# A change to a kernel

A Trainium2 kernel in Tile. Each change is traced through the code before it is run; then its result is given, and at the end why.

## The inputs

From the reference program:

~~~python
kernel_name = 'mk_seq_preln_d2_jaxref_r8_b7c2e4'
~~~

The reference program's inputs, by name, type and shape:

~~~text
L0_attn_x: float32 [8, 1024, 128]
L0_attn_Wq: float32 [256, 128]
L0_attn_Wkv_down: float32 [64, 128]
L0_attn_Wk_up: float32 [256, 64]
L0_attn_Wv_up: float32 [256, 64]
L0_attn_Wo: float32 [128, 256]
L0_ffn_gate_w: float32 [14, 128]
L0_ffn_w1: float32 [14, 128, 256]
L0_ffn_b1: float32 [14, 256]
L0_ffn_w2: float32 [14, 256, 128]
L0_ffn_b2: float32 [14, 128]
L1_attn_Wq: float32 [128, 128]
L1_attn_Wk: float32 [128, 128]
L1_attn_Wv: float32 [128, 128]
L1_attn_Wo: float32 [128, 128]
L1_ffn_router_w: float32 [8, 128]
L1_ffn_W1: float32 [8, 128, 512]
L1_ffn_b1: float32 [8, 512]
L1_ffn_W2: float32 [8, 512, 128]
L1_ffn_b2: float32 [8, 128]
~~~

## The kernel

This version passes the check below. Parts that the changes do not touch are left out, as marked.

~~~python
from contextlib import ExitStack
from types import SimpleNamespace
import concourse.bass as bass
import concourse.tile as tile
from concourse import mybir
from concourse._compat import with_exitstack
F32 = mybir.dt.float32
BF16 = mybir.dt.bfloat16
U32 = mybir.dt.uint32
AF = mybir.ActivationFunctionType
ALU = mybir.AluOpType
AX = mybir.AxisListType
PSUM = bass.MemoryType.PSUM
P = 128
NB = 8
T = 1024
D = 128
CPB = T // P
NCHUNK = NB * CPB
# ... lines 20 to 36 left out
SUB = 64
LOW = 3e38
PAIR = 2
NPAIR = NCHUNK // PAIR
FEPS = 1e-6
E1, F1 = 8, 512
K1 = F1 // P
CAP1 = 1280
STEPS1 = 29
UNIT = 16
BLK = 512
CPK = BLK // P
NBLK = NB * T // BLK
NT1 = NB * T // TW0 + E1 - 1
NT1_MAIN = 36
ROWS1 = E1 * REG0 + TW0
RW1 = 2 * D + 1
L_W1, L_W2, L_B1, L_B2 = 0, F1, F1 + K1 * D, F1 + K1 * D + K1
L_END = L_B2 + D
C_ID, C_CAUS, C_LOW, C_BD, C_HM, C_I14, C_I8, C_SCAN = 0, 128, 264, 392, 536, 540, 554, 562
C_SEL = 192
C_E0 = 626
C_TW = C_E0 + E0
C_J = C_TW + CAP0 // TW0
C_TOK = C_J + NT0
C_END = C_TOK + NCHUNK
@with_exitstack
def tile_two_layers(
    ctx: ExitStack,
    tc: tile.TileContext,
    x, wq, wkd, wku, wvu, wo0, gate, blob0,
    wq1, wkv1, wo1, router, blob1, consts, out,
):
    nc = tc.nc
    keep = ctx.enter_context(tc.tile_pool(name="keep", bufs=1))
    stat = ctx.enter_context(tc.tile_pool(name="stat", bufs=2))
    xs = []
    for b in range(NB):
        xb = keep.tile([P, CPB, D], F32, name=f"x{b}", tag=f"x{b}")
        xs.append(xb)
    for b in range(2):
        nc.sync.dma_start(out=xs[b], in_=x[b].rearrange("(c p) d -> p c d", p=P))
    cst = keep.tile([P, C_END], F32, name="cst")
    nc.scalar.dma_start(out=cst, in_=consts)
    ident = cst[:, C_ID:C_ID + P]
    causal = cst[:, C_CAUS:C_CAUS + SUB]
    below = cst[:, C_LOW:C_LOW + P]
    blockdiag = cst[:, C_BD:C_BD + H1 * VW]
    headmask = cst[:, C_HM:C_HM + 4]
    select = cst[:, C_SEL:C_SEL + 8 * VW]
    scanmask = cst[:, C_SCAN:C_SCAN + NCHUNK]
    ones = keep.tile([P, P], F32, name="ones")
# ... lines 89 to 94 stand in the diff
    def expert_tables(tab, psum, ptag, counts, ne, nt):
        tot = psum.tile([P, ne], F32, name="tot", tag=ptag)
        nc.tensor.matmul(tot, lhsT=ones, rhs=counts, start=True, stop=True)
        per = CAP0 // TW0
        grid = tab.tile([P, ne, per], F32, name="grid")
        nc.vector.tensor_tensor(
            grid, tot.unsqueeze(2).to_broadcast([P, ne, per]),
            cst[:, C_TW:C_TW + per].unsqueeze(1).to_broadcast([P, ne, per]), ALU.is_gt,
        )
        tiles = tab.tile([P, ne], F32, name="tiles")
        nc.vector.tensor_reduce(tiles, grid, AX.X, ALU.add)
        upto = tab.tile([P, ne], F32, name="upto")
        nc.vector.tensor_tensor_scan(upto, ones[:, :ne], tiles, 0.0, ALU.mult, ALU.add)
        base = tab.tile([P, ne], F32, name="base")
        nc.vector.scalar_tensor_tensor(base, upto, float(-TW0), tot, ALU.mult, ALU.add)
        lead = tab.tile([P, ne + 1], F32, name="lead")
        nc.vector.memset(lead[:, ne:], float(ne * REG0))
        nc.vector.tensor_tensor(lead[:, :ne], base, cst[:, C_E0:C_E0 + ne], ALU.add)
        hop = tab.tile([P, ne], F32, name="hop")
        nc.vector.tensor_tensor(hop, lead[:, 1:], lead[:, :ne], ALU.subtract)
        j = cst[:, C_TOK:C_TOK + 1]
        past, hops = (tab.tile([P, ne], F32, name=name) for name in ("past", "hops"))
        nc.vector.tensor_scalar(past, upto, j, None, ALU.is_le)
        nc.vector.tensor_tensor(hops, past, hop, ALU.mult)
        both = tab.tile([P, 2], F32, name="both")
        nc.vector.tensor_reduce(both[:, 0:1], hops, AX.X, ALU.add)
        nc.vector.scalar_tensor_tensor(both[:, 0:1], j, float(TW0), both[:, 0:1], ALU.mult, ALU.add)
        nc.vector.tensor_scalar(both[:, 0:1], both[:, 0:1], lead[:, 0:1], float(ne * REG0), ALU.add, ALU.min)
        nc.vector.tensor_reduce(both[:, 1:2], past, AX.X, ALU.add)
        nc.vector.tensor_scalar(both[:, 1:2], both[:, 1:2], float(ne - 1), None, ALU.min)
        ps = psum.tile([1, 2, P], F32, name="both_t", tag=ptag)
        for i in range(2):
            nc.tensor.transpose(ps[:, i, :], both[:, i:i + 1], ident)
        row_j, exp_j = (tab.tile([1, nt], mybir.dt.int32, name=name) for name in ("row_j", "exp_j"))
        nc.vector.tensor_copy(row_j, ps[:, 0, :nt])
        nc.vector.tensor_copy(exp_j, ps[:, 1, :nt])
        return SimpleNamespace(exp_j=exp_j, row_j=row_j, base=base, tot=tot, upto=upto)
    def looked_up(table, nt, engine, top):
        held = {}
        def value(j):
            if j not in held:
                n = min(6, nt - j)
                _, values = nc.values_load_multi_w_load_instructions(
                    table[0:1, j:j + n], engines=[engine], min_val=0, max_val=top,
                    skip_runtime_bounds_check_because="the table is clamped where it is made",
# ... lines 140 to 157 left out
    with ExitStack() as ph:
        wts = ph.enter_context(tc.tile_pool(name="a_w", bufs=1))
        work = ph.enter_context(tc.tile_pool(name="a_work", bufs=2))
        stat0 = ph.enter_context(tc.tile_pool(name="a_stat", bufs=2))
        sc = ph.enter_context(tc.tile_pool(name="a_sc", bufs=3, space=PSUM))
        big = ph.enter_context(tc.tile_pool(name="a_big", bufs=3, space=PSUM))
# ... lines 164 to 184 left out
        def load_rest():
# ... lines 186 to 190 left out
            pinned(
# ... lines 192 to 195 left out
                in_=nil.unsqueeze(1).to_broadcast([P, E0, TI0 * D]),
# ... lines 197 to 201 left out
            pinned(
                nc.gpsimd.dma_start,
                out=rows_out[NT0_MAIN * TW0:, :].rearrange("(j p i) d -> p j (i d)", p=P, i=TI0),
                in_=nil.unsqueeze(1).to_broadcast([P, NT0 - NT0_MAIN, TI0 * D]),
# ... lines 206 to 208 left out
        def bank(shape=(P, BLK), name="big"):
            return big.tile(list(shape), F32, name=name, tag="big")
        class Norm:
            def __init__(self, b, c0, n, xn, xt):
                self.b, self.c0, self.n, self.xn, self.xt = b, c0, n, xn, xt
                self.off = stat0.tile([P, n], F32, name=f"off{n}", bufs=3)
                self.st = stat0.tile([P, n, 6], F32, name=f"bnst{n}", bufs=2)
            def stats(self, i, n=2):
                for j in range(i, i + n):
                    nc.vector.bn_stats(self.st[:, j, :], xs[self.b][:, self.c0 + j, :])
                for j in range(i, i + n):
                    nc.vector.bn_aggr(mvs[self.b][:, self.c0 + j, :], self.st[:, j, :])
            def power(self):
                cs = slice(self.c0, self.c0 + self.n)
                ve = stat0.tile([P, self.n], F32, name=f"ve{self.n}")
                nc.vector.tensor_scalar(ve, mvs[self.b][:, cs, 1], LN_EPS, None, ALU.add)
                pinned(nc.gpsimd.tensor_tensor, rstds[self.b][:, cs], ve, mhalf[:, :self.n], ALU.pow)
            def offset(self):
                cs = slice(self.c0, self.c0 + self.n)
                nc.vector.scalar_tensor_tensor(
                    self.off, mvs[self.b][:, cs, 0], -1.0, rstds[self.b][:, cs], ALU.mult, ALU.mult
                )
            def scaled(self, i, shared=False):
                for j in (i, i + 1):
                    c = self.c0 + j
# ... lines 234 to 243 left out
            def turned(self, i, n=CPK):
                tp = bank((P, n, P), "tp")
                for j in range(n):
                    nc.tensor.transpose(tp[:, j, :], self.xn[:, self.c0 + i + j, :], ident)
                c = self.c0 + i
                nc.scalar.copy(self.xt[:, c * P:(c + n) * P], tp.rearrange("p c t -> p (c t)"))
        def combined_weights():
            ps = bank((P, 2, 8 * HD0), "lat")
# ... lines 252 to 254 left out
        def values(b, c2):
            ps = bank((P, 2, 8 * HD0), "val")
# ... lines 257 to 264 left out
        def project(n, of_k, h):
# ... lines 266 to 270 left out
            cols = slice(h * BLK, (h + 1) * BLK)
            ps = bank(name="prj")
            nc.tensor.matmul(ps, lhsT=w[:, g * P:(g + 1) * P], rhs=xT[b][:, cols], start=True, stop=True)
            nc.scalar.copy(dst[n][:, cols], ps)
        def largest(n, qc, kb, hp, pools=(big, big)):
# ... lines 276 to 278 left out
            for h, pool in zip((2 * hp, 2 * hp + 1), pools):
                r = slice(32 * h, 32 * h + 32)
                ps = pool.tile([P, BLK], F32, name="big" if pool is big else "st")
                nc.tensor.matmul(
                    ps, lhsT=qTs[n][r, qc * P:(qc + 1) * P], rhs=kTs[n][r, kb * BLK:(kb + 1) * BLK],
# ... lines 284 to 291 left out
        def spread_rows():
            n, qb, nm = spreading.pop(0)
            ps = bank(name="nmt")
# ... lines 295 to 301 left out
            for i in range(3):
                for h in range(4):
                    row = 32 * h + i
                    nc.sync.dma_start(
                        out=nbs[n][row:row + 1, qb * BLK:(qb + 1) * BLK].rearrange("o (c t) -> o c t", c=CPK),
                        in_=parts[i][CPK * h:CPK * (h + 1), :],
                    )
        def scores(n, qb, kc, heads, e):
            cols = slice(qb * BLK, (qb + 1) * BLK)
            for h, pool in heads:
                r = slice(32 * h, 32 * h + 32)
                r3 = slice(32 * h, 32 * h + 3)
                st = pool.tile([P, BLK], F32, name="st" if pool is sc else "big")
# ... lines 315 to 320 left out
        def weigh(n, qb, kc, e, den, half=None):
            b, g = divmod(n, 2)
            key = (n, qb, den)
            if kc == (1 if den else 0):
                vds[key] = pvd.tile([P, BLK], F32, name="den" if den else "num")
            cols = slice(0, BLK) if half is None else slice(half * BLK // 2, (half + 1) * BLK // 2)
            for h in range(4):
                c0 = (4 * g + h) * HD0
                nc.tensor.matmul(
                    vds[key][32 * h:32 * h + 32, cols],
                    lhsT=ones[:, :HD0] if den else vs[b][:, kc, c0:c0 + HD0], rhs=e[:, h, cols],
                    start=kc == (1 if den else 0), stop=kc == CPB - 1 and half != 0,
                )
        def settle(n, qb, pieces):
# ... lines 335 to 338 left out
            s = work.tile([P, BLK], F32, name="dens", bufs=1)
            nc.scalar.copy(s, vds.pop((n, qb, True)))
            w = BLK // pieces
            def divide(i):
                cols = slice(i * w, (i + 1) * w)
                nc.vector.reciprocal(s[:, cols], s[:, cols])
                pinned(
                    nc.gpsimd.tensor_tensor,
                    out_b[:, g, qb * BLK + i * w:qb * BLK + (i + 1) * w], top[:, cols], s[:, cols], ALU.mult,
                )
            return [lambda i=i: divide(i) for i in range(pieces)]
        def numerator(n, qb):
            s = work.tile([P, BLK], F32, name="nums", bufs=1)
            nc.scalar.copy(s, vds.pop((n, qb, False)))
            tops.append(s)
        moving = []
# ... lines 355 to 357 left out
        class Finish:
            def __init__(self, b, c0, n):
                self.b, self.c0, self.n = b, c0, n
                self.shape = [P, n, E0]
                self.flat = "p c e -> p (c e)"
            def project(self, i, n=CPK):
                b, c0 = self.b, self.c0 + i
                ps = bank((P, n, D), "op")
                for j in range(n):
                    c = c0 + j
# ... lines 368 to 372 left out
                xv = xs[b][:, c0:c0 + n, :]
                nc.vector.tensor_tensor(xv, ps, xv, ALU.add)
            def norm(self):
# ... lines 376 to 380 left out
                return Norm(b, self.c0, self.n, self.xn, xT[b])
            def tile(self, name, shape=None, **kw):
                return stat0.tile([P, CPB, *(shape or self.shape)[2:]], F32, name=name, **kw)[:, :self.n]
            def logits(self):
                lg = bank(self.shape, "lg")
                for j in range(self.n):
                    c = self.c0 + j
                    nc.tensor.matmul(
                        lg[:, j, :], lhsT=xT[self.b][:, c * P:(c + 1) * P], rhs=gate_sb, start=True, stop=True
                    )
                mx = self.tile("mx", [P, self.n])
                nc.vector.tensor_reduce(mx, lg, AX.X, ALU.max)
                self.pr = self.tile("pr")
                nc.vector.tensor_tensor(
                    self.pr, lg, mx.unsqueeze(2).to_broadcast(self.shape), ALU.subtract
                )
            def exponentials(self):
                self.ex = self.tile("ex")
                nc.scalar.activation(self.ex, self.pr, AF.Exp)
            def indices(self):
                return cst[:, C_I14:C_I14 + E0].unsqueeze(1).to_broadcast(self.shape)
            def choose(self, k, cand):
                fi = chosen[:, k, self.b, self.c0:self.c0 + self.n]
                nc.vector.tensor_reduce(fi, cand, AX.X, ALU.min)
                oh = self.tile(f"oh{k}_", bufs=2 - k)
                nc.vector.tensor_tensor(oh, cand, fi.unsqueeze(2).to_broadcast(self.shape), ALU.is_equal)
                return oh
            def first(self):
                cand = self.tile("cand")
                nc.vector.scalar_tensor_tensor(cand, self.pr, 0.0, self.indices(), ALU.is_lt, ALU.max)
                self.oh1 = self.choose(0, cand)
            def second(self):
                rest = self.tile("rest", bufs=1)
                nc.vector.scalar_tensor_tensor(rest, self.oh1, -LOW, self.pr, ALU.mult, ALU.add)
# ... lines 415 to 417 left out
            def third(self):
                cand = self.tile("cand")
                nc.vector.tensor_tensor(
                    cand, self.rest, self.top2.unsqueeze(2).to_broadcast(self.shape), ALU.is_lt
# ... lines 422 to 429 left out
            def softmax(self):
                self.p1, self.p2 = (self.tile(name, [P, self.n]) for name in ("p1", "p2"))
                nc.vector.tensor_reduce(self.p1, self.ex, AX.X, ALU.add)
                nc.vector.reciprocal(self.p1, self.p1)
                nc.vector.tensor_tensor(self.p2, self.e2, self.p1, ALU.mult)
            def weights(self):
# ... lines 436 to 439 left out
                for k, p in enumerate((self.p1, self.p2)):
                    nc.vector.tensor_tensor(shares[:, k, self.b, self.c0:self.c0 + self.n], p, s, ALU.mult)
# ... lines 442 to 462 left out
            def rank(self):
                ps = bank([P, E0, self.n], "rk")
# ... lines 465 to 467 left out
                nc.tensor.matmul(
                    ps.rearrange("p e c -> p (e c)"), lhsT=ones, rhs=self.ahead, start=False, stop=True
# ... lines 470 to 475 left out
            def places(self):
                n, b, c0 = self.n, self.b, self.c0
                ats = [stat0.tile([P, CPB], U32, name=f"at{k}") for k in range(2)]
                for k in range(2):
                    mine = ranks[:, k, b, c0:c0 + n]
                    nc.vector.tensor_reduce(mine, self.picks[k], AX.X, ALU.add)
                    to = self.tile("to", [P, n])
                    nc.vector.scalar_tensor_tensor(
                        to, chosen[:, k, b, c0:c0 + n], float(UNIT * REG0), mine, ALU.mult, ALU.add
# ... lines 485 to 487 left out
                def move(j, k):
                    ins = nc.gpsimd.indirect_dma_start(
                        out=rows_in, out_offset=bass.IndirectOffsetOnAxis(ap=ats[k][:, j:j + 1], axis=0),
                        in_=xn[:, c0 + j, :], in_offset=None,
# ... lines 492 to 496 left out
                moving.extend(lambda j=j, k=k: move(j, k) for k in range(2) for j in range(n))
            def choice(self):
                return [
                    self.logits, self.first, self.exponentials, self.second, self.third, self.fourth,
                    self.exponential2, self.count, self.rank, self.places, self.softmax, self.weights,
# ... lines 502 to 513 left out
        norms = [Norm(0, c0, CPK, xn, xT[0]) for c0 in (0, CPK)]
# ... lines 515 to 518 left out
        for f in norms:
            f.offset()
# ... lines 521 to 532 left out
        beside = [norm.offset, lambda: project(0, False, 1), lambda: norm.scaled(0), lambda: norm.scaled(2)]
# ... lines 534 to 541 left out
        for j in range(LEAD):
# ... lines 543 to 547 left out
            if j % 2:
                for _ in range(2):
# ... lines 550 to 556 left out
        def normalised(h0, norm, stats, power, offset, scaled, turned):
# ... lines 558 to 560 left out
            at(h0 + offset, lambda: norm[0].offset())
# ... lines 562 to 609 left out
        for n, qb in blocks:
            for kc in range(CPB):
                for hp in range(2):
                    quiet = h + LEAD >= STEPS
                    if hp == 0:
                        e = work.tile([P, 4, BLK], F32, name="e", bufs=4)
# ... lines 616 to 634 left out
                    for _ in range(2 if quiet else h % 2):
                        if dividing:
                            dividing.pop(0)()
                    if kc % 2 == 1 and hp == 1:
                        for i in range(4):
                            if not quiet:
                                pinned(nc.gpsimd.tensor_tensor, first[:, i, :], first[:, i, :], e[:, i, :], ALU.add)
                            elif h < STEPS - 1:
                                nc.vector.tensor_tensor(first[:, i, :], first[:, i, :], e[:, i, :], ALU.add)
                    if hp == 1:
                        weighing = (n, qb, kc, e)
                        if kc % 2 == 0:
                            first = e
                        else:
                            summing = (n, qb, kc, first)
                    if moving and (quiet or h % 4 == 2):
                        moving.pop(0)()
# ... lines 652 to 659 left out
        weigh(n, qb, CPB - 2, first, den=True)
# ... lines 661 to 664 left out
        s = work.tile([P, BLK], F32, name="dens", bufs=1)
        num, den = (vds.pop((n, qb, d)) for d in (False, True))
        for i in range(CPK + 1):
            if i < CPK:
                cols = slice(i * P, (i + 1) * P)
                nc.vector.reciprocal(s[:, cols], den[:, cols])
                nc.vector.tensor_tensor(
                    outs[NB - 1, 0][:, n % 2, qb * BLK + i * P:qb * BLK + (i + 1) * P], num[:, cols], s[:, cols],
# ... lines 673 to 678 left out
        norm.offset()
# ... lines 680 to 684 left out
        for piece in f.choice():
            piece()
            if piece == f.exponential2:
                nc.scalar.activation(stat0.tile([P, 1], F32, name="unread0"), ones[:, :1], AF.Gelu)
        for piece in moving:
            piece()
    wts1 = ctx.enter_context(tc.tile_pool(name="c_w", bufs=1, side="right"))
# ... lines 692 to 694 left out
    router_sb = wts1.tile([P, E1], F32, name="router_sb")
# ... lines 696 to 698 left out
    restart1 = wts1.tile([P, E1, CPB + 1], F32, name="restart1")
    vas = [wts1.tile([P, PAIR * H1, 2, 16], F32, name=f"va{i}") for i in range(4)]
    nil1 = wts1.tile([P, TI0, RW1], F32, name="nil1")
    counts1 = keep.tile([P, E1], F32, name="counts1")
# ... lines 703 to 707 left out
    def load_layer1():
# ... lines 709 to 711 left out
        nc.sync.dma_start(out=router_sb, in_=router)
# ... lines 713 to 731 left out
    def warm():
        row = wts1.tile([P, D], F32, name="unread")
# ... lines 734 to 741 left out
    def tiles0(ph, first, last):
        work = ph.enter_context(tc.tile_pool(name="b_work", bufs=2, reuse_waits="tile"))
# ... lines 744 to 746 left out
        if first == 0:
# ... lines 748 to 761 left out
        def stage(j):
            e = expert_of(j)
            t = work.tile([P, 1, B_END], F32, name="wt", bufs=4)
            ins = nc.vector.tensor_copy(t, blob[:, bass.ds(e, 1), :]).ins
            if j == 0:
                behind(ins, last_move[0], mybir.DependencyClass.Sync)
            return t[:, 0, :]
# ... lines 769 to 784 left out
        def output0(j, t, w, g):
            ps = py_ps.tile([P, TI0, D], F32, name="py")
# ... lines 787 to 793 left out
            nc.vector.tensor_tensor(
                y, ps, w[:, B_B2:B_B2 + D].unsqueeze(1).to_broadcast([P, TI0, D]), ALU.add
# ... lines 796 to 801 left out
        def places():
            half = NB // 2 * CPB
            shape = [P, half, E0]
            for b in range(0, NB, NB // 2):
                for k in range(2):
                    bs = slice(b, b + NB // 2)
                    pick = work.tile(shape, F32, name="pick", bufs=1)
                    of_expert = chosen[:, k, bs, :].rearrange("p b c -> p (b c)").unsqueeze(2).to_broadcast(shape)
                    yield lambda: nc.vector.tensor_tensor(
                        pick, of_expert, cst[:, C_I14:C_I14 + E0].unsqueeze(1).to_broadcast(shape), ALU.is_equal
                    )
                    yield lambda: nc.vector.tensor_tensor(
                        pick, pick, tables0.base.unsqueeze(1).to_broadcast(shape), ALU.mult
# ... lines 815 to 825 left out
        ):
            placing = places() if first == 0 else iter(())
            made, ahead = [], [fetch(j) for j in range(first, min(first + 4, last))]
            weights = [stage(j) for j in range(first, first + 2)]
            t = ahead.pop(0)
            ready = [(t, turn(t))]
            for j in range(first, last):
                if j + 4 < last:
                    ahead.append(fetch(j + 4))
                if j + 2 < last:
                    weights.append(stage(j + 2))
# ... lines 837 to 863 left out
    pv = keep.tile([P, E1, NCHUNK], F32, name="pv")
    late = ctx.enter_context(tc.tile_pool(name="late", bufs=1))
    blob_1 = late.tile([P, E1, L_END], F32, name="blob_1")
    where1 = late.tile([P, NCHUNK], U32, name="where1")
    with ExitStack() as ph:
        work = ph.enter_context(tc.tile_pool(name="c_work", bufs=2))
        pa = ph.enter_context(tc.tile_pool(name="c_pa", bufs=4, space=PSUM))
        stat1 = ph.enter_context(tc.tile_pool(name="c_stat", bufs=2))
        pk = ph.enter_context(tc.tile_pool(name="c_pk", bufs=1, space=PSUM))
        pm = ph.enter_context(tc.tile_pool(name="c_pm", bufs=3, space=PSUM))
# ... lines 874 to 876 left out
        PPB = CPB // PAIR
        TP = PAIR * P
        gots, accs, norms, xns, xTs, qks, qms, kks, ams = ({} for _ in range(9))
        states, oTs, os_, atts, rows, xT2s = ({} for _ in range(6))
        def at_pair(p):
            b, i = divmod(p, PPB)
            return b, slice(PAIR * i, PAIR * i + PAIR)
        def tokens_of(p):
            b, cs = at_pair(p)
            return rows[b][:, cs, D:2 * D]
        def stats(p):
            x1 = tokens_of(p)
            st = stat1.tile([P, PAIR, 6], F32, name="bnst1")
            mv = stat1.tile([P, PAIR, 2], F32, name="mv1", bufs=6)
# ... lines 891 to 893 left out
            ve = stat1.tile([P, PAIR], F32, name="ve1")
            nc.vector.tensor_scalar(ve, mv[:, :, 1], LN_EPS, None, ALU.add)
            rs = stat1.tile([P, PAIR], F32, name="rs1", bufs=6)
            ins = tc.keep_in_program_order(nc.gpsimd.tensor_tensor(rs, ve, mhalf[:, :PAIR], ALU.pow)).ins
            if gathered[0] == PAIR * NPAIR:
# ... lines 899 to 902 left out
        def offset(p):
            mv, rs = norms[p]
            off = stat1.tile([P, PAIR], F32, name="off", bufs=4)
            nc.vector.scalar_tensor_tensor(off, mv[:, :, 0], -1.0, rs, ALU.mult, ALU.mult)
            norms[p] = off, rs
# ... lines 908 to 920 left out
        def gather(p, i):
            b, cs = at_pair(p)
            if i == 0:
                gots[p] = work.tile([P, PAIR, 2, D], F32, name="got", bufs=3)
            for k in range(2):
                ins = tc.keep_in_program_order(nc.gpsimd.indirect_dma_start(
                    out=gots[p][:, i, k, :], out_offset=None, in_=rows_out,
                    in_offset=bass.IndirectOffsetOnAxis(
                        ap=found[:, b, k, cs.start + i:cs.start + i + 1], axis=0
# ... lines 930 to 932 left out
        def weigh1(p):
            b, cs = at_pair(p)
            if p % PPB == 0:
# ... lines 936 to 940 left out
            for i in range(PAIR):
                c = cs.start + i
                nc.scalar.mul(accs[p][:, i, :], gots[p][:, i, 0, :], shares[:, 0, b, c:c + 1])
        def combine(p, i):
            b, cs = at_pair(p)
            acc, c = accs[p], cs.start + i
# ... lines 947 to 949 left out
            if i == PAIR - 1:
                nc.vector.tensor_scalar(acc, acc, -100.0, 100.0, ALU.max, ALU.min)
                nc.vector.tensor_tensor(tokens_of(p), xs[b][:, cs, :], acc, ALU.add)
        def transposed(dst, src):
            tp = pm.tile([P, PAIR, P], F32, name="tp", tag="pm")
# ... lines 955 to 957 left out
        def front_norm(p):
            xns[p] = xn = work.tile([P, PAIR, D], F32, name="xn")
            normalise(xn, p)
# ... lines 961 to 963 left out
        def front_project(p):
            qks[p] = qk = work.tile([P, 2, TP], F32, name="qk", bufs=4)
            ps = pm.tile([P, 2, TP], F32, name="qk_ps", tag="pm")
# ... lines 967 to 972 left out
        def keys_values(p):
            ps = pm.tile([P, 2, PAIR, D], F32, name="kv_ps", tag="pm")
            xt = xTs.pop(p)
            for i in range(PAIR):
                cols = slice(i * P, (i + 1) * P)
                nc.tensor.matmul(ps[:, 0, i, :], lhsT=xt[:, cols], rhs=wkv_sb[:, D:], start=True, stop=True)
            for i in range(PAIR):
                cols = slice(i * P, (i + 1) * P)
                nc.tensor.transpose(ps[:, 1, i, :], qks[p][:, 1, cols], ident)
            kks[p] = kk = work.tile([P, PAIR, D], F32, name="kk", bufs=3)
            for s in range(2):
                r = slice(SUB * s, SUB * s + SUB)
                nc.scalar.copy(
                    vas[p % 4][r, :, s, :HD1], ps[r, 0].rearrange("p c (h m) -> p (c h) m", h=H1)
                )
            nc.scalar.copy(kk, ps[:, 1])
# ... lines 989 to 991 left out
        def advance(p, i, s):
            if p % PPB == 0 and i == 0 and s == 0:
                states[p, 0, 0] = no_state
                sums[0] = pk.tile([P, H1 * VW], F32, name="sums")
            if p % PPB == PPB - 1 and i == PAIR - 1 and s == 1:
                return
            r = slice(SUB * s, SUB * s + SUB)
            nc.tensor.matmul(
                sums[0].rearrange("p (h m) -> p h m", h=H1), lhsT=kks[p][r, i, :], rhs=vas[p % 4][r, H1 * i:H1 * i + H1, s, :VW],
                start=p % PPB == 0 and i == 0 and s == 0, stop=True, skip_group_check=True,
# ... lines 1002 to 1006 left out
        def scores1(p):
            ams[p] = am = work.tile([P, 4, PAIR, 4, SUB], F32, name="am")
            shape = [P, PAIR * 4, SUB]
            flat = "p c h t -> p (c h) t"
            ps = [pa.tile([P, PAIR, 4, SUB], F32, name="a") for g in range(4)]
            for g in range(2):
                nc.tensor.matmul(
                    ps[g].rearrange(flat), lhsT=low.rearrange("t s j -> t (s j)"),
                    rhs=later.unsqueeze(1).to_broadcast([SUB, PAIR * 4, SUB]), start=True, stop=True,
                )
            for i in range(PAIR):
                for rows_s, s in halves():
                    cols = slice(i * P + SUB * s, i * P + SUB * s + SUB)
                    for g in range(4):
                        r = slice(32 * g, 32 * g + 32)
                        nc.tensor.matmul(
                            ps[g][rows_s, i], lhsT=qks[p][r, 1, cols], rhs=qms[p][r, :, cols],
                            start=g >= 2, stop=True, skip_group_check=g < 2,
                        )
            for g in range(4):
                if g >= 2:
                    nc.vector.tensor_tensor(
                        am[:, g].rearrange(flat), ps[g].rearrange(flat),
                        causal.unsqueeze(1).to_broadcast(shape), ALU.mult,
                    )
                else:
                    nc.scalar.activation(am[:, g].rearrange(flat), ps[g].rearrange(flat), AF.Relu)
        def within(p):
            oT = pm.tile([P, PAIR, 2, 2, SUB], F32, name="oT", tag="pm")
# ... lines 1036 to 1048 left out
        def turned(p):
            os_[p] = o = pm.tile([P, PAIR, 2, 4, 2, VW], F32, name="o", tag="pm")
            oT = oTs.pop(p)
            for i in range(PAIR):
                for _, s in halves():
# ... lines 1054 to 1058 left out
                            start=i == 0 and s == 0, stop=False, skip_group_check=True,
                        )
                for hi in range(2):
                    nc.tensor.matmul(
                        o[:, i, hi].rearrange("p g s m -> p (g s m)"), lhsT=oT[:, i, hi, :],
                        rhs=select, start=False, stop=True, skip_group_check=True,
                    )
        def divide(p):
            o = os_.pop(p)
            z = work.tile([P, PAIR * H1], F32, name="z")
            nc.vector.tensor_scalar(z, o.rearrange("p c r g s m -> p (c r g s) m")[:, :, HD1], FEPS, None, ALU.add)
            nc.vector.reciprocal(z, z)
            atts[p] = att = work.tile([P, PAIR, 2, 8, HD1], F32, name="att")
            for i in range(PAIR):
                nc.vector.tensor_tensor(
                    att[:, i].rearrange("p s r m -> p r s m"),
                    o[:, i].rearrange("p r g s m -> p (r g) s m")[:, :, :, :HD1],
                    z[:, H1 * i:H1 * i + H1].rearrange("p (r s) -> p r s", s=2).unsqueeze(3).to_broadcast(
                        [P, 8, 2, HD1]
                    ),
                    ALU.mult,
                )
        def att_transposed(p):
            att = atts[p]
            tp = pm.tile([P, PAIR, P], F32, name="tp", tag="pm")
            for i in range(PAIR):
                nc.tensor.transpose(tp[:, i, :], att[:, i].rearrange("p s r m -> p (s r m)"), ident)
            atts[p] = work.tile([P, PAIR, 2, SUB], F32, name="attT")
            nc.scalar.copy(atts[p], tp.rearrange("p c (l t) -> p c l t", l=2))
        def project_out(p):
            attT = atts.pop(p)
            py = pm.tile([P, PAIR, D], F32, name="py", tag="pm")
            for i in range(PAIR):
                for lo in range(2):
                    for r, s in halves():
                        nc.tensor.matmul(
                            py[r, i, :], lhsT=attT[r, i, lo, :], rhs=wo_sb[r, lo, :],
                            start=lo == 0, stop=lo == 1,
                        )
            nc.vector.tensor_tensor(tokens_of(p), py, tokens_of(p), ALU.add)
        def back_norm(p):
            b, cs = at_pair(p)
            if p % PPB == 0:
                xT2s[b] = work.tile([P, T], F32, name="xT2", bufs=1)
            normalise(rows[b][:, cs, :D], p)
# ... lines 1104 to 1110 stand in the diff
                self.shape = [P, n, E1]
# ... lines 1112 to 1123 stand in the diff
                nc.vector.tensor_tensor(
# ... lines 1125 to 1131 stand in the diff
                nc.vector.tensor_reduce(self.top, self.ex, AX.X, ALU.add)
                nc.vector.reciprocal(self.top, self.top)
            def choose(self):
                cand = self.tile("cand1")
                nc.vector.scalar_tensor_tensor(
                    cand, self.pr, 0.0, cst[:, C_I8:C_I8 + E1].unsqueeze(1).to_broadcast(self.shape),
                    ALU.is_lt, ALU.max,
                )
                self.which = self.tile("which", [P, self.n])
                nc.vector.tensor_reduce(self.which, cand, AX.X, ALU.min)
                self.oh = self.tile("oh")
                nc.vector.tensor_tensor(
                    self.oh, cand, self.which.unsqueeze(2).to_broadcast(self.shape), ALU.is_equal
                )
            def count(self):
                n = self.n
                mine, ahead = (stat1.tile([P, E1, CPB + 1], F32, name=name, bufs=1) for name in ("mine", "ahead1"))
                if n < CPB:
                    nc.vector.memset(mine, 0.0)
                nc.vector.tensor_copy(mine[:, :, 0], counts1)
                nc.vector.tensor_copy(mine[:, :, 1:n + 1].rearrange("p e c -> p c e"), self.oh)
                flat = "p e c -> p (e c)"
                nc.vector.tensor_tensor_scan(
                    ahead.rearrange(flat), restart1.rearrange(flat), mine.rearrange(flat), 0.0, ALU.mult, ALU.add
                )
                nc.vector.tensor_copy(counts1, ahead[:, :, CPB])
                self.mine, self.ahead = mine[:, :, 1:n + 1], ahead[:, :, :n]
            def rank(self):
                ps = pm.tile([P, E1, self.n], F32, name="rk", tag="pm")
                flat = "p e c -> p (e c)"
                nc.tensor.matmul(ps.rearrange(flat), lhsT=below, rhs=self.mine, start=True, stop=False)
                nc.tensor.matmul(ps.rearrange(flat), lhsT=ones, rhs=self.ahead, start=False, stop=True)
                self.pick = self.tile("cand1")
                nc.vector.tensor_tensor(self.pick, ps.rearrange("p e c -> p c e"), self.oh, ALU.mult)
            def places(self):
                b, c0, n = self.b, self.c0, self.n
                to = self.tile("to1", [P, n])
                nc.vector.tensor_reduce(to, self.pick, AX.X, ALU.add)
                nc.vector.scalar_tensor_tensor(to, self.which, float(UNIT * REG0), to, ALU.mult, ALU.add)
                cs = slice(b * CPB + c0, b * CPB + c0 + n)
                nc.vector.tensor_scalar(where1[:, cs], to, float(TW0), None, ALU.add)
                moving.extend(lambda c=c: move(rows[b], where1[:, b * CPB:(b + 1) * CPB], c) for c in range(c0, c0 + n))
            def keep_top(self):
                c0 = self.b * CPB + self.c0
                nc.vector.tensor_tensor(
                    pv[:, :, c0:c0 + self.n].rearrange("p e c -> p c e"), self.oh,
                    self.top.unsqueeze(2).to_broadcast(self.shape), ALU.mult,
                )
        moves = set()
        def move(row, at, c):
            ins = nc.gpsimd.indirect_dma_start(
                out=rows1, out_offset=bass.IndirectOffsetOnAxis(ap=at[:, c:c + 1], axis=0),
                in_=row[:, c, :], in_offset=None,
            ).ins
            tc.declare_no_dep(ins, group="rows1", reason="rows are distinct")
            tc.add_to_no_dep_group("rows1", ins)
            moves.add(ins.name)
            last = next(
                i for i in reversed(nc.cur_bb.bb.instructions) if i.engine == ins.engine and i.name not in moves
            )
            behind(ins, last.name)
            since.append(ins.name)
        def gather_to(n):
            for h in range(gathered[0], min(n, PAIR * NPAIR)):
                gather(*divmod(h, PAIR))
            gathered[0] = max(n, gathered[0])
        def stage(p, f, *args):
            if 0 <= p < NPAIR:
                f(p, *args)
        def scatter(n):
            for _ in range(n):
                if moving:
                    moving.pop(0)()
        def combined(p):
            weigh1(p)
            combine(p, 0)
            combine(p, 1)
            stats(p)
        slots = {}
        def planned(t, r, plan):
            pieces = (
                r.logits, r.choose, r.exponentials, r.count, r.softmax, r.rank, r.places, r.keep_top,
            )
            for f, (n, slot) in zip(pieces, plan):
                slots.setdefault((t + n, slot), []).append(f)
        for b in range(NB - 2):
            planned(PPB * b + PPB + 2, Route(b, 0, CPB), (
                (0, 2), (1, 0), (1, 0), (2, 0), (2, 0), (3, 0), (3, 1), (3, 1),
            ))
        planned(NPAIR - 2, Route(NB - 2, 0, CPB), (
            (0, 2), (0, 2), (0, 2), (1, -1), (1, -1), (1, 0), (1, 1), (1, 2),
        ))
# ... lines 1224 to 1230 stand in the diff
        front_norm(0)
        front_transposed(0)
# ... lines 1233 to 1251 stand in the diff
            pieces(t, -1)
            gather_to(12 + 2 * t if t > 2 else (10, 13, 16)[t])
            scattered = 1 if 12 + 2 * t < PAIR * NPAIR else 2
            scatter(scattered)
            stage(t + 2, front_transposed)
            stage(t - 2, att_transposed)
            stage(t + 3, combine, 1)
            stage(t, advance, 0, 0)
            stage(t + 3, stats)
            gather_to(13 + 2 * t if t > 2 else (11, 14, 17)[t])
            scatter(scattered)
            stage(t - 3, back_norm)
            pieces(t, 0)
            stage(t + 1, front_project)
            stage(t, advance, 0, 1)
            pieces(t, 1)
            stage(t - 1, turned)
            stage(t - 1, divide)
            stage(t + 3, offset)
            stage(t - 3, back_transposed)
            stage(t - 2, project_out)
            stage(t, advance, 1, 0)
# ... lines 1274 to 1279 stand in the diff
                    store_nil(e)
            elif t < E1 // 2 + E1:
                e = t - E1 // 2
                nc.scalar.dma_start(out=blob_1[:, e, :], in_=blob1[:, e, :])
        assert not slots
        p = NPAIR - 1
        within(p)
        att_transposed(p - 1)
        offset(p - 2)
        back_norm(p - 2)
        scatter(3)
        turned(p)
        divide(p)
        project_out(p - 1)
        back_transposed(p - 2)
        stats(p - 1)
        att_transposed(p)
        project_out(p)
        stats(p)
        offset(p - 1)
        back_norm(p - 1)
        first, second = (Route(NB - 1, c0, CPB // 2) for c0 in (0, CPB // 2))
        first.logits()
        first.choose()
        first.exponentials()
        offset(p)
        back_norm(p)
        back_transposed(p - 1)
        first.count()
        back_transposed(p)
        first.rank()
        second.logits()
        first.places()
        scatter(4)
        first.softmax()
        first.keep_top()
        second.choose()
        second.exponentials()
        second.count()
        second.rank()
        second.places()
        scatter(4)
        second.softmax()
        assert not moving
        second.keep_top()
    out_rows = out.rearrange("b t d -> (b t) d")
    with ExitStack() as ph:
        tab = ph.enter_context(tc.tile_pool(name="d_tab", bufs=1, reuse_waits="tile"))
        over = tab.tile([1, 1], mybir.dt.int32, name="over")
        tables = SimpleNamespace()
        def tiles1(main, first, last):
            work = main.enter_context(tc.tile_pool(name="d_work", bufs=2, reuse_waits="tile"))
            px = main.enter_context(tc.tile_pool(name="d_px", bufs=2, space=PSUM, reuse_waits="tile"))
            ph_ps = main.enter_context(tc.tile_pool(name="d_ph", bufs=4, space=PSUM, reuse_waits="tile"))
            py_ps = main.enter_context(tc.tile_pool(name="d_py", bufs=2, space=PSUM, reuse_waits="tile"))
            if first == 0:
                with tc.manual_schedule(engines={mybir.EngineType.PE, mybir.EngineType.DVE}):
                    tables.__dict__.update(expert_tables(tab, px, "px", counts1, E1, NT1).__dict__)
                    most = tab.tile([1, 1], F32, name="most")
                    nc.vector.tensor_reduce(most, tables.tot[0:1, 1:], AX.X, ALU.max)
                    more = tab.tile([1, 1], F32, name="more")
                    nc.vector.tensor_scalar(more, tables.upto[0:1, E1 - 1:], float(-NT1_MAIN), 0.0, ALU.add, ALU.max)
                    nc.vector.scalar_tensor_tensor(over, most, float(-CAP1), more, ALU.add, ALU.max)
            row_of1 = looked_up(tables.row_j, NT1, mybir.EngineType.SP, E1 * REG0)
            expert_of1 = looked_up(tables.exp_j, NT1, mybir.EngineType.DVE, E1 - 1)
            def fetch1(j):
                r = row_of1(j)
                t = work.tile([P, TI0, RW1], F32, name="xr", bufs=6)
                nc.sync.dma_start(
                    out=t.rearrange("p i d -> p (i d)"),
                    in_=rows1[bass.ds(r, TW0), :].rearrange("(p i) d -> p (i d)", i=TI0),
                )
                return t
            def stage1(j):
                e = expert_of1(j)
                t = work.tile([P, 1, L_END], F32, name="wt", bufs=3)
                nc.vector.tensor_copy(t, blob_1[:, bass.ds(e, 1), :])
                return t[:, 0, :]
            def turn1(t):
                ps = px.tile([P, TI0, P], F32, name="px")
                for i in range(TI0):
                    nc.tensor.transpose(ps[:, i, :], t[:, i, :D], ident)
                xt = work.tile([P, TW0], F32, name="xt", bufs=3)
# ... lines 1363 to 1373 left out
            def output1(t, w, g):
                ps = py_ps.tile([P, TI0, D], F32, name="py")
# ... lines 1376 to 1384 left out
                nc.vector.tensor_tensor(
                    y, ps, w[:, L_B2:L_B2 + D].unsqueeze(1).to_broadcast([P, TI0, D]), ALU.add
# ... lines 1387 to 1397 left out
            ):
                made, ahead = [], [fetch1(j) for j in range(first, min(first + 4, last))]
                t = ahead.pop(0)
                ready = [(t, stage1(first), turn1(t))]
                for j in range(first, last):
# ... lines 1403 to 1418 left out
        with tc.If(crowd > 0):
            with ExitStack() as main:
                tiles1(main, NT1_MAIN, NT1)
            dropped(tc, nc, SimpleNamespace(
                pv=pv, ones=ones, below=below, scanmask=scanmask, ident=ident, blob_1=blob_1,
# ... lines 1424 to 1426 left out
def dropped(ph, tc, nc, v):
    res = ph.enter_context(tc.tile_pool(name="e_res", bufs=1))
    work = ph.enter_context(tc.tile_pool(name="e_work", bufs=2))
    psum = ph.enter_context(tc.tile_pool(name="e_ps", bufs=2, space=PSUM))
    ones, pv = v.ones, v.pv
    full = [P, E1, NCHUNK]
    thr = res.tile([P, E1], F32, name="thr")
    nc.vector.memset(thr, 0.0)
    cmp = res.tile(full, F32, name="cmp")
    def wide(t):
        return t.unsqueeze(2).to_broadcast(full)
    def count(t):
        n = work.tile([P, E1], F32, name="n")
        nc.vector.tensor_reduce(n, t, AX.X, ALU.add)
        ps = psum.tile([P, E1], F32, name="pc", tag="pc")
        nc.tensor.matmul(ps, lhsT=ones, rhs=n, start=True, stop=True)
        return ps
    for i in range(STEPS1):
        bit = 0.5 ** i
        cand = work.tile([P, E1], F32, name="candidate")
        nc.vector.tensor_scalar(cand, thr, bit, None, ALU.add)
        nc.vector.tensor_tensor(cmp, pv, wide(cand), ALU.is_ge)
        up = work.tile([P, E1], F32, name="up")
        nc.vector.tensor_scalar(up, count(cmp), float(CAP1), bit, ALU.is_ge, ALU.mult)
        nc.vector.tensor_tensor(thr, thr, up, ALU.add)
    above = res.tile(full, F32, name="above")
    nc.vector.tensor_tensor(above, pv, wide(thr), ALU.is_gt)
    room = work.tile([P, E1], F32, name="room")
    nc.vector.tensor_scalar(room, count(above), -1.0, float(CAP1), ALU.mult, ALU.add)
    at = res.tile(full, F32, name="at")
    nc.vector.tensor_tensor(at, pv, wide(thr), ALU.is_equal)
    flat = "p e c -> p (e c)"
    before = psum.tile(full, F32, name="pc", tag="pc")
    nc.tensor.matmul(before.rearrange(flat), lhsT=v.below, rhs=at.rearrange(flat), start=True, stop=True)
    total = psum.tile(full, F32, name="pc", tag="pc")
    nc.tensor.matmul(total.rearrange(flat), lhsT=ones, rhs=at.rearrange(flat), start=True, stop=True)
    nc.vector.tensor_copy(cmp, v.scanmask.unsqueeze(1).to_broadcast(full))
# ... lines 1464 to 1481 left out
    for blk in range(NBLK):
# ... lines 1483 to 1492 left out
        xt = work.tile([P, BLK], F32, name="xt")
        nc.vector.tensor_copy(xt, tp.rearrange("p c t -> p (c t)"))
        g = work.tile([P, K1, BLK], F32, name="g")
        for k in range(K1):
            ps = psum.tile([P, BLK], F32, name="ph")
            nc.tensor.matmul(ps, lhsT=w[:, L_W1 + k * P:L_W1 + (k + 1) * P], rhs=xt, start=True, stop=True)
            nc.scalar.activation(g[:, k, :], ps, AF.Relu, bias=w[:, L_B1 + k:L_B1 + k + 1])
        py = psum.tile([P, CPK, D], F32, name="py")
# ... lines 1501 to 1507 left out
        nc.vector.tensor_tensor(
            y, py, w[:, L_B2:L_B2 + D].unsqueeze(1).to_broadcast([P, CPK, D]), ALU.add
# ... lines 1510 to 1517 left out
def _constants(np):
# ... lines 1519 to 1530 left out
    c[:, C_I8:C_I8 + E1] = np.arange(E1) / UNIT
# ... lines 1532 to 1537 left out
def kernel(**inputs):
# ... lines 1539 to 1542 left out
    given = {
# ... lines 1544 to 1571 left out
        "blob1": np.concatenate(
            [
                a["L1_ffn_W1"].transpose(1, 0, 2),
                a["L1_ffn_W2"].reshape(E1, K1, P, D).transpose(2, 0, 1, 3).reshape(P, E1, K1 * D),
                a["L1_ffn_b1"].reshape(E1, K1, P).transpose(2, 0, 1),
                np.broadcast_to(a["L1_ffn_b2"], (P, E1, D)),
# ... lines 1578 to 1584 left out
    for name, v in given.items():
        v = np.ascontiguousarray(v)
        arrays[f"in_{name}"] = v
        args.append(nc.dram_tensor(f"in_{name}", v.shape, mybir.dt.from_np(v.dtype), kind="ExternalInput").ap())
    args.append(nc.dram_tensor("out_x", (NB, T, D), F32, kind="ExternalOutput").ap())
# ... lines 1590 to 1593 left out
~~~

## The check

Each version is built for the chip and then run in the instruction-level simulator with its race detector on. The run must end, and the outputs must be finite and agree with the reference within bounds. A version can fail by a data race, a semaphore race, a deadlock, NaN or inf, wrong values, a read of memory that it has not written, or a refusal by the build. The simulator fills memory that was never written with NaN and refuses most reads of bytes that still belong to an earlier tile. Tile gives a tile its slot at its first write; tiles of one tag take their slots in the order in which the code first writes them, while other ready work may be reordered; a deadlock over slots is found when the kernel is built.

## Change 1, to the kernel above

~~~diff
--- before.py
+++ after.py
@@ -89,6 +89,13 @@
     nc.gpsimd.memset(ones, 1.0)
     mhalf = keep.tile([P, CPB], F32, name="mhalf")
     nc.gpsimd.memset(mhalf, -0.5)
+    ones_b = ones.bitcast(BF16)
+    def keep_busy(bank, n):
+        for _ in range(n):
+            nc.tensor.matmul(
+                bank.rearrange("p (a b) -> p a b", a=2), lhsT=ones_b[:, :P],
+                rhs=ones_b.unsqueeze(1).to_broadcast([P, 2, 2 * P]), start=True, stop=True,
+            )
     xT = [None] * NB
     mvs = [keep.tile([P, CPB, 2], F32, name=f"mv{b}", tag=f"mv{b}") for b in range(NB)]
     rstds = [keep.tile([P, CPB], F32, name=f"rs{b}", tag=f"rs{b}") for b in range(NB)]
@@ -1104,7 +1111,18 @@
         def back_transposed(p):
             b, cs = at_pair(p)
             transposed(xT2s[b][:, cs.start * P:cs.stop * P], rows[b][:, cs, :D])
-        moving = []
+        moving, lgs = [], {}
+        def pair_logits(p):
+            b, cs = at_pair(p)
+            if p % PPB == 0:
+                lgs[b] = stat1.tile([P, CPB, E1], F32, name="lgs", bufs=1)
+            lg = pm.tile([P, PAIR, E1], F32, name="lg", tag="pm")
+            for i in range(PAIR):
+                c = cs.start + i
+                nc.tensor.matmul(
+                    lg[:, i, :], lhsT=xT2s[b][:, c * P:(c + 1) * P], rhs=router_sb, start=True, stop=True
+                )
+            nc.vector.tensor_copy(lgs[b][:, cs, :], lg)
         class Route:
             def __init__(self, b, c0, n):
                 self.b, self.c0, self.n = b, c0, n
@@ -1112,12 +1130,15 @@
             def tile(self, name, shape=None):
                 return stat1.tile([P, CPB, *(shape or self.shape)[2:]], F32, name=name, bufs=1)[:, :self.n]
             def logits(self):
-                lg = pm.tile(self.shape, F32, name="lg", tag="pm")
-                for j in range(self.n):
-                    c = self.c0 + j
-                    nc.tensor.matmul(
-                        lg[:, j, :], lhsT=xT2s[self.b][:, c * P:(c + 1) * P], rhs=router_sb, start=True, stop=True
-                    )
+                if self.b in lgs:
+                    lg = lgs[self.b]
+                else:
+                    lg = pm.tile(self.shape, F32, name="lg", tag="pm")
+                    for j in range(self.n):
+                        c = self.c0 + j
+                        nc.tensor.matmul(
+                            lg[:, j, :], lhsT=xT2s[self.b][:, c * P:(c + 1) * P], rhs=router_sb, start=True, stop=True
+                        )
                 mx = self.tile("mx1", [P, self.n])
                 nc.vector.tensor_reduce(mx, lg, AX.X, ALU.max)
                 self.pr = self.tile("pr1")
@@ -1125,7 +1146,7 @@
                     self.pr, lg, mx.unsqueeze(2).to_broadcast(self.shape), ALU.subtract
                 )
             def exponentials(self):
-                self.ex = self.tile("ex1")
+                self.ex = self.pr
                 nc.scalar.activation(self.ex, self.pr, AF.Exp)
             def softmax(self):
                 self.top = self.tile("top", [P, self.n])
@@ -1224,7 +1245,8 @@
         def pieces(t, slot):
             for f in slots.pop((t, slot), ()):
                 f()
-        gather_to(4)
+        keep_busy(pm.tile([P, BLK], F32, name="unread", tag="pm"), 44)
+        gather_to(3)
         combined(0)
         gather_to(6)
         offset(0)
@@ -1233,19 +1255,23 @@
         combined(1)
         gather_to(8)
         front_project(0)
+        offset(1)
+        front_norm(1)
+        keys_values(0)
         combined(2)
         gather_to(9)
-        offset(1)
-        front_norm(1)
+        scores1(0)
         front_transposed(1)
         offset(2)
         store_nil(E1)
         for t in range(NPAIR):
             stage(t + 3, weigh1)
-            stage(t, keys_values)
+            if t:
+                stage(t, keys_values)
             stage(t + 2, front_norm)
             stage(t + 3, combine, 0)
-            stage(t, scores1)
+            if t:
+                stage(t, scores1)
             stage(t - 1, advance, 1, 1)
             stage(t - 1, within)
             stage(t - 3, offset)
@@ -1274,6 +1300,8 @@
             if t == NPAIR - 1:
                 scatter(5)
             stage(t - 2, stats)
+            if t - 3 < NPAIR - PPB:
+                stage(t - 3, pair_logits)
             pieces(t, 2)
             if t < E1 // 2:
                 for e in range(2 * t, 2 * t + 2):
~~~

### Trace

1. The diff, in order.
 - `ones_b = ones.bitcast(BF16)` and `keep_busy`: a bf16 view of `ones`, plus matmuls into a bank passed by the caller.
 - `pair_logits`: `lgs[b]` in `stat1` (bufs=1, [128,8,8] F32) and a PSUM tile `lg` [128,2,8] of tag "pm".
 - `Route.logits`: reads `lgs[b]` where present, otherwise makes the old PSUM tile.
 - `exponentials`: `self.ex = self.pr` replaces the tile "ex1".
 - Prologue: 44 matmuls into a "pm" bank; `gather_to(4)` becomes `gather_to(3)`; `offset(1)` and `front_norm(1)` move up; `keys_values(0)` and `scores1(0)` leave the loop.
 - Loop: `if t:` guards both, and `pair_logits` runs for `t - 3 < NPAIR - PPB`.

2. `keep_busy` operands. `ones` is [128,128] F32, so the view is [128,256] bf16. `ones_b[:, :P]` is 128x128; the moving operand [128,2,256] has 512 columns; the output [128,512] F32 is 2 KiB, one bank. Bits 0x3F800000 split into bf16 0.0 and 1.0, both finite, and `nc.gpsimd.memset(ones, 1.0)` writes them. The Trainium skill's PSUM page limits a matmul to one bank of 512 fp32 columns, which is met exactly. Every call has `start=True`, and nothing reads the result. The next owner of that bank must wait for these writes, but no later instruction is needed to finish them.

3. PSUM space. Pools `c_pa` 4, `c_pk` 1 and `c_pm` 3 make 8 banks, unchanged. The new tiles share "pm". `lg` of `pair_logits` is drained at once by `nc.vector.tensor_copy(lgs[b][:, cs, :], lg)`.

4. Prologue gathers. `gather_to(3)` issues h = 0, 1, 2: pair 0 complete and pair 1 half. `combined(0)` needs only pair 0. `gather_to(6)` completes pairs 1 and 2. `gather_to(8)` starts pair 3, which takes the "got" slot of pair 0 (bufs=3), last read in `combined(0)`. `gather_to(9)` starts pair 4 in pair 1's slot, after `combined(1)`. No read comes before its gather.

5. Moved work. `offset(1)` needs `norms[1]`, set by `stats(1)` inside `combined(1)`, which is earlier. `keys_values(0)` needs `qks[0]` from `front_project(0)`, just above, and `xTs[0]` from `front_transposed(0)`. `scores1(0)` follows `combined(2)`; it fills four "a" tiles (bufs=4) and drains them itself. The `if t:` guards stop a second `xTs.pop(0)`. `front_norm(1)` uses the second "xn" slot (bufs=2), and pair 2 reuses slot 0 at t=0, after `front_transposed(0)`. Lines 989 to 991, after `keys_values`, are left out.

6. `pair_logits` in the loop. PPB = 4 and NPAIR = 32, so it covers pairs 0 to 27, batches 0 to 6.
 - t=3: pair 0 creates `lgs[0]`; its transpose is made by `back_transposed` earlier in the same trip.
 - t=6: pair 3 is written before `pieces(6, 2)` runs Route 0's `logits`. All eight chunks are then written.
 - t=7: `lgs[1]` reuses the slot; the last read of `lgs[0]` was at t=6.
 - t=30: pair 27 comes before Route 6's `logits` at slot (30,2).
 - t=31: p=28 is excluded, so 7 is not in `lgs` and the last two Routes take the old branch. Coverage is complete.

7. In-place Exp. Does anything need `pr` after Exp? Only `choose` reads it, and every plan runs `choose` before `exponentials`. Input and output of the activation are the same elements. Values are right; the lifetime is different, though: "pr1" (bufs=1) now lives until `softmax` reads `self.ex`.

8. Planned Routes under that lifetime. Route b runs `logits` at t=4b+6 and `softmax` at 4b+8; the next `logits` is at 4b+10. Route 5 starts at t=26 and its softmax is at 28; Route 6 has `logits` at 30 and `softmax` at (31,-1). No overlap there.

9. The tail. Printed order: `first.logits()`, `first.choose()`, `first.exponentials()`, ..., `first.rank()`, `second.logits()`, `first.places()`, `scatter(4)`, `first.softmax()`. `second.logits` makes a new "pr1" and first writes it with the VectorE subtraction. The only slot holds `first.pr`, which is now `first.ex`, still to be read by `nc.vector.tensor_reduce(self.top, self.ex, AX.X, ALU.add)`. Before the change that reduce read "ex1", next written by `second.exponentials` after `first.softmax`, so no inversion existed.

10. Can the inversion dissolve? The subtraction must wait for the slot's release, and the release needs the later reduce, also on VectorE. The Trainium skill's TensorE page calls VectorE's queue strict FIFO, so if the subtraction is emitted first the reduce never starts. The escape is for the build to place the reduce earlier: its inputs are ready after `first.exponentials`, and "top" was freed by Route 6's `keep_top`. That is possible if VectorE work is free to move in this phase. The kernel does fix VectorE order elsewhere: `tc.manual_schedule(engines={mybir.EngineType.PE, mybir.EngineType.DVE})`. Whether the same covers this phase is in left-out lines (874 to 876 may be the place). The hand-placed trips, with only GpSimd instructions marked individually for order, suit an ordered VectorE but do not prove it.

11. Other single-buffer tags in the tail: `mx1` ends inside `logits`; `cand1`, `which`, `oh`, `mine`, `ahead1`, `to1` and `top` of `second` come after `first.keep_top`. Only "pr1" is inverted. SBUF growth is nil: "lgs" takes 256 bytes per partition and "ex1" gives back 256.

12. Weighing. Matmul legality, gathers, coverage and values close. One fault remains: a single-slot tile rewritten in program order before its last reader on the same engine. With VectorE in program order the build would find a slot deadlock; with free reordering the version would pass. The forecast is a deadlock in the tail at `second.logits`, with real uncertainty because the scheduling mode is not printed.

Verdict before the run: it deadlocks (chance of passing: 40 in 100).

### Result

The version deadlocked.

~~~text
DeadlockException: Deadlock detected!
Tile pr1_22834 (needed by I-22835, InstTensorTensor from kernel.py::1145) is waiting for a slot of tag 'pr1' (without tag= or offset=, a tile's tag is its name) of pool 'c_stat' (bufs=1); all of that tag's slots are held by pr1_22794.
If the tiles on a line above must be live at the same time, raise bufs= for their tag or give some of them another tag.
  line 1618, in kernel: with tile.TileContext(nc) as tc:
~~~

## Trying a fix

Step 9 found this fault. In the message, pr1_22834, first written by I-22835 (line 1145, the subtraction in `second.logits`), waits for pr1_22794, which is `first.pr` kept as `first.ex`. Running `first.softmax()` before `second.logits()` supplies the missing last read and keeps the in-place Exp.

~~~diff
--- before.py
+++ after.py
@@ -1337,8 +1337,8 @@
         back_transposed(p)
         first.rank()
+        first.softmax()
         second.logits()
         first.places()
         scatter(4)
-        first.softmax()
         first.keep_top()
         second.choose()
~~~

The sum over `first.ex` now precedes the write that needs the single "pr1" slot, so the wait points backwards. The "top" slot is free after Route 6's `keep_top`, and `first.keep_top` still precedes `second.softmax`. Buffer counts and SBUF space do not change, and the scatter order stays. What remains is a fault the build stop hid: a race or a semaphore fault from the moved prologue work or `pair_logits`, both of which touch left-out lines. Chance of passing: 87 in 100.

The patched version passed the check.

The run confirms that the order in the tail was the fault, and no second one showed; the patched version was not run on a chip. The patch cures the fault for the check and keeps the in-place Exp. It only puts the sum of `first.softmax` before the subtraction in `second.logits`, as the one slot requires. Restoring `self.tile("ex1")` in `exponentials` should also end this wait, at the price of that part of the change and 256 bytes per partition; that was not run.

## Why change 1 failed

A single slot passes on only when its last reader has run, so that reader must not be written behind the next tile's first write when the build keeps their order. The rule comes from the message (one slot, held) together with the order in the code. Before the change `ex1` was a tag of its own, and `pr1` was last read by `first.exponentials`, ahead of `second.logits`.

On a chip. The build stops while the instructions are being ordered, so no program exists and nothing reaches a chip.

The trace in hindsight. Step 9 decided it: it names the tag, the waiting write and the late reader. Step 7 prepared it with the longer lifetime, and step 8 rightly clears the planned Routes 0 to 6.

Step 10 left open whether the reduce could be moved earlier, since the scheduling mode lies in left-out lines; the result shows that it was not moved in this build. Its pointer to lines 874 to 876 remains a guess. No second fault was named, and the patched version showed none.

To carry over. When a result is written in place into a single-buffer tile, find the new last reader and check, at every place where two users of the tag are interleaved and the build may keep their order, that it is written before the next user's first write, or that the tag has a slot for each.
